# State-space scan: the accumulation of y moves from GpSimd to the Vector engine, with its semaphores renumbered

A Trainium2 kernel in raw Bass, reviewed for correctness before it was run.

## The reference

~~~python
import numpy as np
import jax
import jax.numpy as jnp
def _softmax(x, axis=-1):
    return jax.nn.softmax(x, axis=axis)
def _gelu(x):
    return jax.nn.gelu(x, approximate=True)
def _silu(x):
    return jax.nn.silu(x)
def _sigmoid(x):
    return jax.nn.sigmoid(x)
def _layernorm(x, axis=-1, eps=1e-05):
    m = jnp.mean(x, axis=axis, keepdims=True)
    v = jnp.var(x, axis=axis, keepdims=True)
    return (x - m) / jnp.sqrt(v + eps)
def _scatter_add(tgt, idx, src, axis=0):
    return tgt.at[idx].add(src)
def _segment_sum(src, seg, n):
    return jax.ops.segment_sum(src, seg, n)
kernel_name = 'mk_decoder_preln_d1_seqx_r8_d7a0a1'
def setup_inputs(seed: int=0):
    np.random.seed(seed)
    _w = jnp.asarray
    def _rec_inputs():
        import jax
        import jax.numpy as jnp
        _rk = jax.random.key(seed)
        x = 7.22e-05 + 1 * jax.random.normal(jax.random.fold_in(_rk, 1), (8, 128, 512), jnp.float32)
        _lenS = 128 - jax.random.randint(jax.random.fold_in(_rk, 7), (8,), 0, max(1, 128 // 4) + 1, jnp.int32)
        _lenS2 = 128 - jax.random.randint(jax.random.fold_in(_rk, 8), (8,), 0, max(1, 128 // 4) + 1, jnp.int32)
        _ctx_4096P = jax.random.normal(jax.random.fold_in(_rk, 11), (8, 16, 512), jnp.float32)
        _ctx_4096c = jax.random.dirichlet(jax.random.fold_in(_rk, 511), 0.3 * jnp.ones((16,), jnp.float32), (8, 128))
        _ctx_4096t = jnp.einsum('bsk,bkd->bsd', _ctx_4096c, _ctx_4096P)
        _ctx_4096t = _ctx_4096t * jax.lax.rsqrt(jnp.mean(jnp.square(_ctx_4096t)) + 1e-12) * 0.953939
        ctx_4096 = 4.13588e-05 + 0.999923 * (_ctx_4096t + 0.3 * jax.random.normal(jax.random.fold_in(_rk, 611), (8, 128, 512), jnp.float32))
        _validS = jnp.arange(128)[None, :] < _lenS[:, None]
        _validS2 = jnp.arange(128)[None, :] < _lenS2[:, None]
        _causal = jnp.tril(jnp.ones((128, 128), dtype=bool))
        mask_BxSxS2_bk0 = jnp.logical_not(jnp.broadcast_to(_validS2[:, None, :], (8, 128, 128)))
        return (x, ctx_4096, mask_BxSxS2_bk0)
    x, ctx_4096, mask_BxSxS2_bk0 = _rec_inputs()
    def _L0_attn_setup():
        import jax, jax.numpy as jnp
        import numpy as np
        import math
        D_MODEL = 256
        D_STATE = 16
        EXPAND = 2
        D_INNER = D_MODEL * EXPAND
        DT_RANK = math.ceil(D_MODEL / 16)
        BATCH, SEQ_LEN = (2, 64)
        key = jax.random.key(seed)
        ks = jax.random.split(key, 6)
        x = jax.random.normal(ks[0], (BATCH, SEQ_LEN, D_INNER), dtype=jnp.float32)
        A_log = jnp.log(jax.random.uniform(ks[1], (D_INNER, D_STATE), minval=0.5, maxval=16.0, dtype=jnp.float32))
        D = jnp.ones((D_INNER,), dtype=jnp.float32)
        x_proj_w = 0.02 * jax.random.normal(ks[2], (DT_RANK + 2 * D_STATE, D_INNER), dtype=jnp.float32)
        dt_init_std = DT_RANK ** (-0.5)
        dt_proj_w = jax.random.uniform(ks[3], (D_INNER, DT_RANK), minval=-dt_init_std, maxval=dt_init_std, dtype=jnp.float32)
        dt = jnp.exp(jax.random.uniform(ks[4], (D_INNER,), dtype=jnp.float32) * (math.log(0.1) - math.log(0.001)) + math.log(0.001))
        dt = jnp.clip(dt, 0.0001, None)
        dt_proj_b = dt + jnp.log(-jnp.expm1(-dt))
        return {'x': x, 'A_log': A_log, 'D': D, 'x_proj_w': x_proj_w, 'dt_proj_w': dt_proj_w, 'dt_proj_b': dt_proj_b}
    _L0_attn_all = _L0_attn_setup()
    _L0_attn_in = {k: v for k, v in _L0_attn_all.items() if k in ('A_log', 'D', 'x_proj_w', 'dt_proj_w', 'dt_proj_b')}
    del _L0_attn_all
    def _L0_xattn_setup():
        import jax, jax.numpy as jnp
        import numpy as np
        B, LQ, LK, D, H, DH = (2, 128, 128, 512, 32, 128)
        EPS = 1e-05
        def _rmsnorm(x, weight):
            var = jnp.mean(jnp.square(x), axis=-1, keepdims=True)
            return x * jax.lax.rsqrt(var + EPS) * weight
        key = jax.random.key(seed)
        ks = jax.random.split(key, 8)
        scale = 0.02
        return {'hidden_states': jax.random.normal(ks[0], (B, LQ, D), jnp.float32), 'key_value_states': jax.random.normal(ks[1], (B, LK, D), jnp.float32), 'attention_mask': jax.random.randint(ks[2], (B, LQ, LK), 0, 2) > 0, 'position_bias': jax.random.normal(ks[3], (H, LQ, LK), jnp.float32), 'ln_weight': jnp.ones((D,), jnp.float32), 'w_q': jax.random.normal(ks[4], (H * DH, D), jnp.float32) * scale, 'w_k': jax.random.normal(ks[5], (H * DH, D), jnp.float32) * scale, 'w_v': jax.random.normal(ks[6], (H * DH, D), jnp.float32) * scale, 'w_out': jax.random.normal(ks[7], (D, H * DH), jnp.float32) * scale}
    _L0_xattn_all = _L0_xattn_setup()
    _L0_xattn_in = {k: v for k, v in _L0_xattn_all.items() if k in ('position_bias', 'ln_weight', 'w_q', 'w_k', 'w_v', 'w_out')}
    del _L0_xattn_all
    def _L0_ffn_setup():
        import jax, jax.numpy as jnp
        import numpy as np
        B_SZ, S, D_IN, D_OUT = (4, 512, 512, 512)
        E, R = (16, 16)
        key = jax.random.key(seed)
        ks = jax.random.split(key, 6)
        x = jax.random.normal(ks[0], (B_SZ, S, D_IN), dtype=jnp.float32)
        W = jax.random.normal(ks[1], (D_OUT, D_IN), dtype=jnp.float32) * (1.0 / np.sqrt(D_IN))
        b = jax.random.normal(ks[2], (D_OUT,), dtype=jnp.float32) * 0.01
        A = jax.random.normal(ks[3], (E, R, D_IN), dtype=jnp.float32) * (1.0 / np.sqrt(D_IN))
        Bw = jax.random.normal(ks[4], (E, D_OUT, R), dtype=jnp.float32) * (1.0 / np.sqrt(R))
        probs = jax.random.uniform(ks[5], (E,), dtype=jnp.float32)
        probs = probs / jnp.sum(probs)
        return {'x': x, 'W': W, 'b': b, 'A': A, 'B': Bw, 'probs': probs}
    _L0_ffn_all = _L0_ffn_setup()
    _L0_ffn_in = {k: v for k, v in _L0_ffn_all.items() if k in ('W', 'b', 'A', 'B', 'probs')}
    del _L0_ffn_all
    return {'x': x, 'ctx_4096': ctx_4096, 'mask_BxSxS2_bk0': mask_BxSxS2_bk0, 'L0_attn_A_log': _L0_attn_in['A_log'], 'L0_attn_D': _L0_attn_in['D'], 'L0_attn_x_proj_w': _L0_attn_in['x_proj_w'], 'L0_attn_dt_proj_w': _L0_attn_in['dt_proj_w'], 'L0_attn_dt_proj_b': _L0_attn_in['dt_proj_b'], 'L0_xattn_position_bias': _L0_xattn_in['position_bias'], 'L0_xattn_ln_weight': _L0_xattn_in['ln_weight'], 'L0_xattn_w_q': _L0_xattn_in['w_q'], 'L0_xattn_w_k': _L0_xattn_in['w_k'], 'L0_xattn_w_v': _L0_xattn_in['w_v'], 'L0_xattn_w_out': _L0_xattn_in['w_out'], 'L0_ffn_W': _L0_ffn_in['W'], 'L0_ffn_b': _L0_ffn_in['b'], 'L0_ffn_A': _L0_ffn_in['A'], 'L0_ffn_B': _L0_ffn_in['B'], 'L0_ffn_probs': _L0_ffn_in['probs']}
def reference(x, ctx_4096, mask_BxSxS2_bk0, L0_attn_A_log, L0_attn_D, L0_attn_x_proj_w, L0_attn_dt_proj_w, L0_attn_dt_proj_b, L0_xattn_position_bias, L0_xattn_ln_weight, L0_xattn_w_q, L0_xattn_w_k, L0_xattn_w_v, L0_xattn_w_out, L0_ffn_W, L0_ffn_b, L0_ffn_A, L0_ffn_B, L0_ffn_probs):
    import jax
    import jax.numpy as jnp
    def _L0_attn_ref(x, A_log, D, x_proj_w, dt_proj_w, dt_proj_b):
        import jax, jax.numpy as jnp
        import numpy as np
        import math
        D_MODEL = 256
        D_STATE = 16
        EXPAND = 2
        D_INNER = D_MODEL * EXPAND
        DT_RANK = math.ceil(D_MODEL / 16)
        BATCH, SEQ_LEN = (2, 64)
        A = -jnp.exp(A_log)
        xp = jnp.einsum('bld,rd->blr', x, x_proj_w)
        dt_in = xp[..., :DT_RANK]
        B = xp[..., DT_RANK:DT_RANK + D_STATE]
        C = xp[..., DT_RANK + D_STATE:]
        dt = jax.nn.softplus(jnp.einsum('blr,dr->bld', dt_in, dt_proj_w) + dt_proj_b)
        dA = jnp.exp(dt[..., None] * A)
        dBx = dt[..., None] * B[:, :, None, :] * x[..., None]
        def step(h, inp):
            dA_t, dBx_t, C_t = inp
            h = dA_t * h + dBx_t
            y = jnp.einsum('bdn,bn->bd', h, C_t)
            return (h, y)
        h0 = jnp.zeros((x.shape[0], D_INNER, D_STATE), dtype=x.dtype)
        _, ys = jax.lax.scan(step, h0, (jnp.moveaxis(dA, 1, 0), jnp.moveaxis(dBx, 1, 0), jnp.moveaxis(C, 1, 0)))
        y = jnp.moveaxis(ys, 0, 1) + D * x
        return y
    def _L0_xattn_ref(hidden_states, key_value_states, attention_mask, position_bias, ln_weight, w_q, w_k, w_v, w_out):
        import jax, jax.numpy as jnp
        import numpy as np
        B, LQ, LK, D, H, DH = (2, 128, 128, 512, 32, 128)
        EPS = 1e-05
        def _rmsnorm(x, weight):
            var = jnp.mean(jnp.square(x), axis=-1, keepdims=True)
            return x * jax.lax.rsqrt(var + EPS) * weight
        x = _rmsnorm(hidden_states, ln_weight)
        b, lq, _ = x.shape
        lk = key_value_states.shape[1]
        h_q = (x @ w_q.T).reshape(b, lq, H, DH)
        h_k = (key_value_states @ w_k.T).reshape(b, lk, H, DH)
        h_v = (key_value_states @ w_v.T).reshape(b, lk, H, DH)
        score = jnp.einsum('bqhd,bkhd->bhqk', h_q, h_k)
        score = score + position_bias[None]
        m = attention_mask[:, None]
        score = jnp.where(m, score, -jnp.inf)
        score = jax.nn.softmax(score, axis=-1)
        score = jnp.where(m, score, 0.0)
        attn = jnp.einsum('bhqk,bkhd->bqhd', score, h_v).reshape(b, lq, H * DH)
        out = attn @ w_out.T
        return hidden_states + out
    def _L0_ffn_ref(x, W, b, A, B, probs):
        import jax, jax.numpy as jnp
        import numpy as np
        B_SZ, S, D_IN, D_OUT = (4, 512, 512, 512)
        E, R = (16, 16)
        out = jnp.einsum('bsd,od->bso', x, W) + b
        h = jnp.einsum('bsd,erd->bser', x, A)
        contrib = jnp.einsum('bser,e,eor->bso', h, probs, B)
        return out + contrib
    x = x + _L0_attn_ref(_layernorm(x, axis=-1), L0_attn_A_log, L0_attn_D, L0_attn_x_proj_w, L0_attn_dt_proj_w, L0_attn_dt_proj_b)
    x = x + _L0_xattn_ref(_layernorm(x, axis=-1), ctx_4096, mask_BxSxS2_bk0, L0_xattn_position_bias, L0_xattn_ln_weight, L0_xattn_w_q, L0_xattn_w_k, L0_xattn_w_v, L0_xattn_w_out)
    x = x + _L0_ffn_ref(_layernorm(x, axis=-1), L0_ffn_W, L0_ffn_b, L0_ffn_A, L0_ffn_B, L0_ffn_probs)
    return x
_drawn_inputs = setup_inputs
def setup_inputs(seed=0):
    import zlib
    import numpy as np
    out = dict(_drawn_inputs(seed))
    spreads = {'L0_attn_D': (1.0, 0.2), 'L0_xattn_ln_weight': (1.0, 0.6)}
    factors = {'L0_attn_A_log': 5.424,
     'L0_attn_x_proj_w': 2.738,
     'L0_attn_dt_proj_w': 8.0,
     'L0_attn_dt_proj_b': 3.828,
     'L0_ffn_b': 29.916,
     'L0_ffn_probs': 3.138}
    for name, (base, spread) in spreads.items():
        noise = np.random.default_rng([zlib.crc32(name.encode()), seed]).standard_normal(out[name].shape)
        drawn = base * np.exp(spread * noise) if base else spread * noise
        out[name] = jnp.asarray(drawn.astype(out[name].dtype))
    for name, factor in factors.items():
        out[name] = (out[name] * factor).astype(out[name].dtype)
    return out
~~~

## The kernel before

This version passed the check below.

Parts that the change does not touch are left out, as marked.

~~~python
from contextlib import ExitStack
import concourse.bass as bass
from concourse import mybir
F32 = mybir.dt.float32
F32R = mybir.dt.float32r
BF16 = mybir.dt.bfloat16
U8 = mybir.dt.uint8
ALU = mybir.AluOpType
ACT = mybir.ActivationFunctionType
AX_X = mybir.AxisListType.X
P = 128
B = 8
S = 128
D = 512
C = D // P
T = B * S
H = 32
N = 16
R = 16
RX = R + 2 * N
G = 4
NG = H // G
HB = B // 2
HT = HB * S
KP = 2 * G
STEPS = 2 * H
TRI = 3
SCANS = N // TRI
REST = N - TRI * SCANS
J = TRI * C
E = 16
ER = E * 16 // P
WARM = 24
V_LN2 = 4
K_LN2 = 2
KZ = 5
EPS = 1e-5
MASKED = -1e30
def decoder_layer(nc, a):
    k_dram = nc.dram_tensor("k_scratch", (STEPS, P, HT), F32, kind="Internal").ap()
    v_dram = nc.dram_tensor("v_scratch", (STEPS, P, HT), F32, kind="Internal").ap()
    xp_dram = nc.dram_tensor("xp_scratch", (2, N, T), F32, kind="Internal").ap()
    v_dram_g = v_dram.rearrange("(q h) p x -> q p h x", h=G)
    with ExitStack() as whole:
        def sb(stack, name, shape, dt=F32, side="left"):
            return stack.enter_context(nc.sbuf_tensor(name, shape, dt, side=side))
        acc = whole.enter_context(nc.psum_tensor("acc", [P, 4, 512], F32))
        misc = whole.enter_context(nc.psum_tensor("misc", [P, 4, 512], F32))
# ... lines 49 to 59 left out
        with ExitStack() as low:
            ctx_hi = sb(low, "ctx_hi", [P, C, T], F32R, "right")
            ctx_lo = sb(low, "ctx_lo", [P, C, T], F32R, "right")
            wraw = sb(low, "wraw", [P, C, G * P], F32, "right")
            wk_hi = sb(low, "wk_hi", [P, C, G * P], F32R, "right")
            wk_lo = sb(low, "wk_lo", [P, C, G * P], F32R, "right")
            wv_hi = sb(low, "wv_hi", [P, C, G * P], F32R, "right")
            wv_lo = sb(low, "wv_lo", [P, C, G * P], F32R, "right")
# ... lines 68 to 80 left out
        with ExitStack() as scan:
# ... lines 82 to 87 left out
            negA = sb(scan, "negA", [P, C, N])
            dskip = sb(scan, "dskip", [P, C])
            dtb = sb(scan, "dtb", [P, C])
            xpw = sb(scan, "xpw", [P, C, RX])
# ... lines 92 to 97 left out
        wq_hi = [sb(whole, f"wq_hi{i}", [P, C, P], F32R) for i in pair]
        wq_lo = [sb(whole, f"wq_lo{i}", [P, C, P], F32R) for i in pair]
        wo_raw = [sb(whole, f"wo_raw{i}", [P, D]) for i in pair]
        wo_hi = [sb(whole, f"wo_hi{i}", [P, D], F32R) for i in pair]
        wo_lo = [sb(whole, f"wo_lo{i}", [P, D], F32R) for i in pair]
        k_sb = [sb(whole, f"k_sb{i}", [P, HT]) for i in pair]
        v_sb = [sb(whole, f"v_sb{i}", [P, HB, P]) for i in pair]
        q_sb = [sb(whole, f"q_sb{i}", [P, HT]) for i in pair]
        prob = [sb(whole, f"prob{i}", [P, HB, S]) for i in pair]
        pt_sb = [sb(whole, f"pt_sb{i}", [P, HB, S]) for i in pair]
        bias = [sb(whole, f"bias{i}", [P, S]) for i in pair]
        bm = [sb(whole, f"bm{i}", [P, HB, S]) for i in pair]
        negm = [sb(whole, f"negm{i}", [P, HB]) for i in pair]
        psum = [sb(whole, f"psum{i}", [P, HB]) for i in pair]
        rec = [sb(whole, f"rec{i}", [P, HB]) for i in pair]
        ot_hi = [sb(whole, f"ot_hi{i}", [P, HT], F32R) for i in pair]
        ot_lo = [sb(whole, f"ot_lo{i}", [P, HT], F32R) for i in pair]
        w_tok = w[:, :, :].rearrange("p c (h d) -> p (c h) d", d=D)
        xp_sb = base[:, 0:2, :].rearrange("p h t -> p (h t)")
        ctx_raw = base[:, :, :].rearrange("p (c h) t -> p c (h t)", c=C)
        def sem(name):
            return whole.enter_context(nc.semaphore(name))
        x_in = [sem(f"x_in{i}") for i in range(2)]
        ctx_in = [sem(f"ctx_in{i}") for i in range(C)]
        params_in, x_again, wraw_in = sem("params_in"), sem("x_again"), sem("wraw_in")
        k_stored = [sem(f"k_stored{i}") for i in range(2)]
        v_stored = [sem(f"v_stored{i}") for i in range(2)]
        xp_stored = sem("xp_stored")
        bc_in = [sem(f"bc_in{i}") for i in range(TRI)]
        wq_in = [sem(f"wq_in{i}") for i in pair]
        wo_in = [sem(f"wo_in{i}") for i in pair]
        kb_in = [sem(f"kb_in{i}") for i in pair]
        v_in = [sem(f"v_in{i}") for i in pair]
        ffn_in, out_stored = sem("ffn_in"), sem("out_stored")
        ident_set, ident_done, mask_done = sem("ident_set"), sem("ident_done"), sem("mask_done")
        ctx_hi_done, ctx_lo_done = sem("ctx_hi_done"), sem("ctx_lo_done")
        wk_hi_0, wk_lo_0 = sem("wk_hi_0"), sem("wk_lo_0")
        w_hi_done, w_lo_done = sem("w_hi_done"), sem("w_lo_done")
        k_done, k_evac, v_done, v_evac = sem("k_done"), sem("k_evac"), sem("v_done"), sem("v_evac")
        ln_var, ln_log, ln_exp = sem("ln_var"), sem("ln_log"), sem("ln_exp")
        ln1_done = sem("ln1_done")
        xt_ps, xt_evac, xp_ps, xp_evac, dt_ps = sem("xt_ps"), sem("xt_evac"), sem("xp_ps"), sem("xp_evac"), sem("dt_ps")
        sp_max, sp_abs, sp_exp = sem("sp_max"), sem("sp_abs"), sem("sp_exp")
        sp_log, sp_rest, sp_done, u_done = sem("sp_log"), sem("sp_rest"), sem("sp_done"), sem("u_done")
        a_exp, a_neg = sem("a_exp"), sem("a_neg")
        y_ready, da_free, da_ready = sem("y_ready"), sem("da_free"), sem("da_ready")
        dbx_done, prod_done = sem("dbx_done"), sem("prod_done")
        yt_ps, x1_done, zn_done, zt_ps = sem("yt_ps"), sem("x1_done"), sem("zn_done"), sem("zt_ps")
        z_hi_done, z_lo_done = sem("z_hi_done"), sem("z_lo_done")
        wq_hi_done, wq_lo_done = sem("wq_hi_done"), sem("wq_lo_done")
        wo_hi_done, wo_lo_done = sem("wo_hi_done"), sem("wo_lo_done")
        q_done, q_evac, s_done, sb_done = sem("q_done"), sem("q_evac"), sem("s_done"), sem("sb_done")
        bm_done = sem("bm_done")
        mx_done, exp_done, rec_done, recv_done = sem("mx_done"), sem("exp_done"), sem("rec_done"), sem("recv_done")
        p_ready, t_done, pt_evac, pv_done = sem("p_ready"), sem("t_done"), sem("pt_evac"), sem("pv_done")
        ot_hi_done, ot_lo_done, o_done, x2_done = sem("ot_hi_done"), sem("ot_lo_done"), sem("o_done"), sem("x2_done")
        eb_done, weff_ps, weff_sum = sem("eb_done"), sem("weff_ps"), sem("weff_sum")
        weff_hi_done, weff_lo_done = sem("weff_hi_done"), sem("weff_lo_done")
        ln3_done, bias_added, zf_ps = sem("ln3_done"), sem("bias_added"), sem("zf_ps")
        zf_hi_done, zf_lo_done, f_done, out_ready = sem("zf_hi_done"), sem("zf_lo_done"), sem("f_done"), sem("out_ready")
        dve_chain = sem("dve_chain")
        block = whole.enter_context(nc.Block())
        def pipeline(eng, step, behind=lambda g: None):
            for g in range(4):
                step(g, g, 0)
                behind(g)
            with eng.Fori(2, H // 2 - 1) as i:
                for p in pair:
                    step(2 * i + p, p, 0)
            for g in range(H - 2, H + 4):
                step(g, g, g // H)
            with eng.Fori(H // 2 + 2, H - 1) as i:
                for p in pair:
                    step(2 * i + p, p, 1)
            for g in range(STEPS - 2, STEPS + 3):
                step(g, g, 1)
        def known(g):
            return isinstance(g, int)
        def runs(g):
            return not known(g) or 0 <= g < STEPS
        def in_count(g, p, n):
            return n * (g // 2 + 1) if known(g) else n // 2 * (g - p) + n
        @block.sync
        def _(sp):
            for c in range(C):
                sp.dma_start(wraw[:, c], a["wk"][0][:, c]).then_inc(ctx_in[c], 16)
                sp.dma_start(ctx_raw[:, c], a["ctxT"][:, c]).then_inc(ctx_in[c], 16)
            for i in range(2):
                sp.dma_start(w_tok[:, HB * i:HB * (i + 1)],
                             a["x"][HB * i:HB * (i + 1)].rearrange("b t d -> t b d")).then_inc(x_in[i], 16)
            for dst, src in ((negA, "A_log"), (dskip, "D"), (dtb, "dt_b"), (xpw, "xp_w"), (dtw, "dt_w"), (lnw, "ln_w")):
                sp.dma_start(dst[:], a[src]).then_inc(params_in, 16)
            sp.dma_start(maskraw[:], a["mask"].rearrange("b q k -> q b k")).then_inc(params_in, 16)
# ... lines 191 to 193 left out
            def v_store(g, q):
                sp.wait_ge(v_evac, B * g + 2 * q + 2)
                sp.dma_start(v_dram_g[NG * (q // 2) + g, :, :, 2 * P * (q % 2):2 * P * (q % 2 + 1)],
                             vst[q % 2][:, :, :, :].rearrange("p h b d -> p h (b d)")).then_inc(v_stored[q % 2], 16)
            def load_w(w_of_group, c):
# ... lines 199 to 227 left out
            def load_kb(g, h, p):
                sp.dma_start(k_sb[p][:], k_dram[g]).then_inc(kb_in[p], 16)
                sp.dma_start(bias[p][:], a["pbias"][h]).then_inc(kb_in[p], 16)
            k_group(NG - 2, True)
            sp.wait_ge(prod_done, C * N)
            for g in range(2):
                load_wq(g, g)
            v_group(NG - 2, True)
            k_group(NG - 1, False)
            v_store(NG - 1, 0)
            for i in range(2):
                sp.wait_ge(k_stored[i], 16 * KP // 2 * NG)
            sp.wait_ge(v_stored[1], 16 * 2 * (NG - 1))
            sp.wait_ge(v_stored[0], 16 * 2 * (NG - 1) + 16)
            sp.wait_ge(yt_ps, B)
            load_kb(0, 0, 0)
# ... lines 244 to 261 left out
            def behind(g):
                if g == 0:
                    v_store(NG - 1, 1)
                if g == 1:
                    v_store(NG - 1, 2)
                if g == 2:
                    v_store(NG - 1, 3)
                    for i in range(2):
                        sp.wait_ge(v_stored[i], 16 * 2 * NG)
                    sp.wait_ge(v_done, B * NG)
                    sp.dma_start(ffn_w[:], a["ffn_w"]).then_inc(ffn_in, 16)
                if g == 3:
# ... lines 274 to 284 left out
        def _(pe):
# ... lines 286 to 289 left out
            def k_part(j, bank, c):
                hd, half = slice(j // 2 * P, (j // 2 + 1) * P), slice(j % 2 * HT, (j % 2 + 1) * HT)
                return three(acc[:, bank], wk_hi[:, c, hd], wk_lo[:, c, hd], ctx_hi[:, c, half], ctx_lo[:, c, half],
                             c == 0, c == C - 1)
            def k_sum(g, j):
# ... lines 295 to 309 left out
            for c in range(C):
                pe.wait_ge(ctx_hi_done, c + 1)
                for j in range(4):
                    w_part, m_part = slice(j // 2 * P, (j // 2 + 1) * P), slice(j % 2 * HT, (j % 2 + 1) * HT)
                    pe.matmul(acc[:, j], wk_hi[:, c, w_part], ctx_hi[:, c, m_part], start=(c == 0), stop=False)
                pe.wait_ge(ctx_lo_done, c + 1)
                pe.wait_ge(wk_lo_0, c + 1)
                for j in range(4):
                    w_part, m_part = slice(j // 2 * P, (j // 2 + 1) * P), slice(j % 2 * HT, (j % 2 + 1) * HT)
                    pe.matmul(acc[:, j], wk_hi[:, c, w_part], ctx_lo[:, c, m_part], start=False, stop=False)
                    mm = pe.matmul(acc[:, j], wk_lo[:, c, w_part], ctx_hi[:, c, m_part], start=False, stop=(c == C - 1))
                    if c == C - 1:
                        mm.then_inc(k_done, 1)
# ... lines 323 to 340 left out
                    mm = pe.transpose(misc[:, 2 * min(c, 1) + b // HB, b % HB * S:(b % HB + 1) * S],
                                      w_tok[:, b, c * P:(c + 1) * P], ident[:])
                mm.then_inc(xt_ps, 1)
            def x_proj(c):
                pe.wait_ge(xt_evac, c + 1)
                for half in range(2):
                    mm = pe.matmul(misc[0:RX, half], xpw[:, c], y[:, c, half * HT:(half + 1) * HT],
                                   start=(c == 0), stop=(c == C - 1))
                if c == C - 1:
                    mm.then_inc(xp_ps, 1)
            k_sum_0(4)
            k_sum_0(5)
            x_chunk(0)
            x_chunk(1)
            k_sum_0(6)
            x_chunk(2)
            pe.wait_ge(params_in, 16 * 7)
            x_proj(0)
            x_proj(1)
            x_chunk(3)
            x_proj(2)
            x_proj(3)
            k_sum_0(7)
            pe.wait_ge(w_lo_done, 1)
            v_sum(0, 0, True)
            pe.wait_ge(xp_evac, 1)
            for c in range(2):
                dt_proj(c)
            v_sum(0, 1, True)
            for c in range(2, C):
                dt_proj(c)
            for b in range(2, B):
                v_sum(0, b, True)
            def k_group(g, js):
                pe.wait_ge(w_lo_done, 2 * g)
                for j in js:
                    k_sum(g, j)
            def v_group(g, bs=range(B)):
                pe.wait_ge(w_lo_done, 2 * g + 1)
                for b in bs:
                    v_sum(g, b)
            with pe.Fori(1, SCANS + 1) as g:
                k_group(g, range(KP))
                v_group(g)
            k_group(NG - 2, range(KP))
            pe.wait_ge(y_ready, C * N + C)
            for b in range(B):
                if b >= 4:
                    pe.wait_ge(x1_done, b - 3)
                for c in range(C):
                    mm = pe.transpose(misc[:, b % 4, c * P:(c + 1) * P], y[:, c, b * S:(b + 1) * S], ident[:])
                mm.then_inc(yt_ps, 1)
            v_group(NG - 2)
            k_group(NG - 1, range(KZ))
            for c in range(C):
                if c >= 2:
                    pe.wait_ge(z_lo_done, c - 1)
                for b in range(B):
                    if c == 0:
                        pe.wait_ge(zn_done, b + 1)
                    mm = pe.transpose(misc[:, 2 * (c % 2) + b // HB, b % HB * S:(b % HB + 1) * S],
                                      w_tok[:, b, c * P:(c + 1) * P], ident[:])
                mm.then_inc(zt_ps, 1)
                if KZ + c < KP:
                    k_sum(NG - 1, KZ + c)
                else:
                    v_group(NG - 1, [KZ + c - KP])
            v_group(NG - 1, range(KZ + C - KP, 2))
            pe.wait_ge(z_lo_done, C)
            def weff_sum_of(c):
                if c == 0:
                    pe.wait_ge(eb_done, ER)
                    pe.wait_ge(q_evac, STEPS)
                else:
                    pe.wait_ge(weff_sum, c)
                for e in range(ER):
                    mm = pe.matmul(psQ, ea_sb[:, e, c * P:(c + 1) * P], eb_sb[:, e], start=(e == 0), stop=(e == ER - 1))
                mm.then_inc(weff_ps, 1)
            def f_input(half, *free):
                bank = acc if half else misc
                for c in range(C):
                    pe.wait_ge(*free[c])
                    for b in range(HB):
                        if c == 0:
                            pe.wait_ge(ln3_done, half * HB + b + 1)
                        mm = pe.transpose(bank[:, c, b * S:(b + 1) * S], xn[:, half * HB + b, c * P:(c + 1) * P], ident[:])
                    mm.then_inc(zf_ps, 1)
            def step(g, par, half):
                p = par % 2
                if known(g) and STEPS <= g <= STEPS + 1:
                    weff_sum_of(2 * (g - STEPS))
# ... lines 432 to 460 left out
                if runs(g - 3):
                    h = (g - 3) % H if known(g) else 1
                    q = 1 - p
                    if known(g) and g == 3:
                        pe.wait_ge(k_evac, KP * NG)
                        pe.wait_ge(v_evac, B * NG)
                    pe.wait_ge(ot_lo_done, g - 2)
                    pe.wait_ge(wo_lo_done, g - 2)
# ... lines 469 to 483 left out
            def behind(g):
                if g <= 2:
                    v_group(NG - 1, range(2 * g + 2, 2 * g + 4))
            pipeline(pe, step, behind)
            for half in range(2):
# ... lines 489 to 503 left out
        def _(act):
# ... lines 505 to 531 left out
            def group(g, states, bc_loads):
                steps = [(t, c) for t in range(states) for c in range(C)]
                copies = [(k_copy, j) for j in range(KP)] + [(v_copy, b) for b in range(B)]
                for i, (copy, j) in enumerate(copies):
# ... lines 536 to 538 left out
                    if i == KP:
                        act.wait_ge(k_done, KP * g + KP)
                        split_w(2 * g + 2, wk_hi)
                    if known(g) and g == SCANS + 1 and i == KP + V_LN2:
                        inverse_root(2, slice(0, B))
                    if i % 4 != 3 and steps:
                        t, c = steps.pop(0)
                        dA_exp(g, t, c)
                        if c == C - 1 and t < bc_loads:
                            load_bc(TRI * (g - 1) + t + 2, (t + 2) % TRI)
                    copy(g, j)
            for c in range(C):
                act.wait_ge(ctx_in[c], 32)
                act.activation(wk_hi[:, c], wraw[:, c], ACT.Copy).then_inc(wk_hi_0, 1)
                act.activation(ctx_hi[:, c], ctx_raw[:, c], ACT.Copy).then_inc(ctx_hi_done, 1)
            act.wait_ge(ident_done, 1)
# ... lines 555 to 579 left out
            k_copy(0, 7, True)
            split_w(2, wk_hi)
            v_copy(0, 0, True)
            def softplus_exp(c):
# ... lines 584 to 610 left out
            group(SCANS, TRI, TRI - 1)
            group(SCANS + 1, REST, 0)
            g = NG - 1
            act.wait_ge(v_done, B * g)
            split_w(2 * g + 1, wv_hi)
# ... lines 616 to 675 left out
            def behind(g):
                if g <= 2:
                    for b in range(2 * g + 2, 2 * g + 4):
                        v_copy(NG - 1, b)
            pipeline(act, step, behind)
            high_weff(range(3, C))
# ... lines 682 to 689 left out
        def _(dve):
# ... lines 691 to 702 left out
            def refine(n, part):
                dve.wait_ge(ln_exp, n)
                link(dve.tensor_tensor(tmp8[:, part], rstd[:, part], rstd[:, part], ALU.mult))
                link(dve.tensor_tensor(tmp8[:, part], tmp8[:, part], var[:, part], ALU.mult))
                link(dve.tensor_scalar(tmp8[:, part], tmp8[:, part], -0.5, 1.5, ALU.mult, ALU.add))
                link(dve.tensor_tensor(rstd[:, part], rstd[:, part], tmp8[:, part], ALU.mult))
            def norm(out, tile, b):
                return dve.tensor_scalar(out, tile, mv[:, b, 0:1], rstd[:, b:b + 1], ALU.subtract, ALU.mult)
            for c in range(C):
                dve.wait_ge(ctx_hi_done, c + 1)
                dve.tensor_tensor(ctx_lo[:, c], ctx_raw[:, c], ctx_hi[:, c].bitcast(F32), ALU.subtract).then_inc(ctx_lo_done, 1)
            everyone = slice(0, B)
            for i in range(2):
                dve.wait_ge(x_in[i], 16)
                moments(w_tok, range(HB * i, HB * (i + 1)))
            dve.tensor_scalar(var[:], mv[:, :, 1], EPS, None, ALU.add).then_inc(ln_var, 1)
            refine(1, everyone)
            for b in range(B):
                norm(w_tok[:, b], w_tok[:, b], b).then_inc(ln1_done, 1)
            dve.wait_ge(params_in, 16 * 7)
            dve.tensor_scalar(maskadd[:], maskraw[:], 1.0, -MASKED, ALU.subtract, ALU.mult).then_inc(mask_done, 1)
            dve.tensor_reduce(anykey[:], maskraw[:], AX_X, ALU.max).then_inc(mask_done, 1)
            def softplus_max(c):
                dve.wait_ge(dt_ps, c + 1)
                dve.tensor_scalar(dt_[:, c].rearrange("p (h t) -> p h t", t=HT), misc[:, 2 * (c % 2):2 * (c % 2) + 2],
                                  dtb[:, c:c + 1], 0.0, ALU.add, ALU.max).then_inc(sp_max, 1)
            def rest_of_one(c):
                e, v = w[:, c], v_tile[c]
                dve.wait_ge(sp_exp, c + 1)
                link(dve.tensor_scalar(v, e, 1.0, -1.0, ALU.add, ALU.add))
                dve.tensor_tensor(v, e, v, ALU.subtract).then_inc(sp_rest, 1)
            def softplus_sum(c):
                v = v_tile[c]
                dve.wait_ge(sp_rest, c + 1)
                dve.wait_ge(sp_log, c + 1)
                link(dve.tensor_tensor(v, v, u[:, c], ALU.add))
                dve.tensor_tensor(dt_[:, c], dt_[:, c], v, ALU.add).then_inc(sp_done, 1)
            v_tile = [dA[c][:, :, :].rearrange("p b s -> p (b s)") for c in range(2)] + [bc[2][:, c] for c in range(2)]
            softplus_max(0)
            softplus_max(1)
            rest_of_one(0)
            softplus_max(2)
            rest_of_one(1)
            softplus_max(3)
            rest_of_one(2)
            rest_of_one(3)
            for c in range(C):
                softplus_sum(c)
                if c < 2:
                    dve.wait_ge(sp_done, c + 1)
                    dve.memset(dA[c][:, :, 0:1], 0.0).then_inc(da_free, 1)
            def dbx(g, t, c):
                j = J * (g - 1) + C * t + c
                dve.wait_ge(y_ready, j + 1)
                if c == 0:
                    dve.wait_ge(bc_in[t], 16 * g)
                dve.tensor_tensor(w[:, c], u[:, c], bc[t][:, 0], ALU.mult).then_inc(dbx_done, 1)
            def scan_step(g, t, c):
                j = J * (g - 1) + C * t + c
                dve.wait_ge(dbx_done, j + 1)
                dve.wait_ge(da_ready, j + 1)
                dve.tensor_tensor_scan(w[:, c], dA[c % 2][:, :, :].rearrange("p b s -> p (b s)"), w[:, c], 0.0,
                                       ALU.mult, ALU.add).then_inc(da_free, 1)
            def times_c(g, t, c):
                j = J * (g - 1) + C * t + c
                dve.wait_ge(da_free, j + 3)
                dve.tensor_tensor(w[:, c], w[:, c], bc[t][:, 1], ALU.mult).then_inc(prod_done, 1)
            def states(g, count):
                steps = [(g, t, c) for t in range(count) for c in range(C)]
                dbx(*steps[0])
                for i, now in enumerate(steps):
                    if i + 1 < len(steps):
                        dbx(*steps[i + 1])
                    if i:
                        times_c(*steps[i - 1])
                    scan_step(*now)
                times_c(*steps[-1])
            with dve.Fori(1, SCANS + 1) as g:
                states(g, TRI)
            states(SCANS + 1, REST)
            dve.wait_ge(x_again, 16)
            for b in range(B):
                dve.wait_ge(yt_ps, b + 1)
                dve.tensor_tensor(base[:, b], base[:, b], misc[:, b % 4], ALU.add).then_inc(x1_done, 1)
            dve.wait_ge(x1_done, B)
            moments(base, range(B))
            dve.tensor_scalar(var[:], mv[:, :, 1], EPS, None, ALU.add).then_inc(ln_var, 1)
            refine(2, everyone)
            for b in range(B):
                last = norm(w_tok[:, b], base[:, b], b)
            link(last)
            moments(w_tok, range(B))
            link(dve.tensor_tensor(tmp8[:], mv[:, :, 0], mv[:, :, 0], ALU.mult))
            link(dve.tensor_tensor(tmp8[:], tmp8[:], mv[:, :, 1], ALU.add))
            dve.tensor_scalar(var[:], tmp8[:], EPS, None, ALU.add).then_inc(ln_var, 1)
            for b in range(B):
                last = dve.tensor_tensor(base[:, b], base[:, b], w_tok[:, b], ALU.add)
            link(last)
            refine(3, everyone)
            for b in range(B):
                dve.tensor_scalar(w_tok[:, b], w_tok[:, b], rstd[:, b:b + 1], None, ALU.mult).then_inc(zn_done, 1)
            for c in range(C):
                dve.wait_ge(z_hi_done, c + 1)
                dve.scalar_tensor_tensor(z_lo[:, c].rearrange("p (h t) -> p h t", t=HT), misc[:, 2 * (c % 2):2 * (c % 2) + 2],
                                         lnw[:, c:c + 1], z_hi[:, c].bitcast(F32).rearrange("p (h t) -> p h t", t=HT),
                                         ALU.mult, ALU.subtract).then_inc(z_lo_done, 1)
            def step(g, par, half):
                p = par % 2
                if runs(g - 2):
                    sh = (g - 2) // H if known(g) else half
                    dve.wait_ge(exp_done, g - 1)
                    dve.reciprocal(rec[p][:], psum[p][:]).then_inc(rec_done, 1)
                    dve.wait_ge(rec_done, g - 1)
                    dve.tensor_tensor(rec[p][:], rec[p][:], anykey[:, sh * HB:(sh + 1) * HB], ALU.mult).then_inc(recv_done, 1)
                    dve.wait_ge(recv_done, g - 1)
                    dve.tensor_tensor(prob[p][:], prob[p][:], rec[p][:, :].unsqueeze(2).to_broadcast([P, HB, S]),
                                      ALU.mult).then_inc(p_ready, 1)
                    if known(g) and g >= STEPS:
                        sum_weff(2 * (g - STEPS))
                    dve.wait_ge(t_done, g - 1)
                    if not known(g) or g > 3:
                        dve.wait_ge(pv_done, g - 3)
                    dve.tensor_copy(pt_sb[p][:, :, :].rearrange("p b q -> p (b q)"), psT).then_inc(pt_evac, 1)
                if runs(g - 1):
# ... lines 827 to 829 left out
                    if not known(g) or g > 2:
                        dve.wait_ge(t_done, g - 2)
                    dve.tensor_tensor(prob[q][:], psS.rearrange("p (b k) -> p b k", k=S), bm[q][:], ALU.add).then_inc(sb_done, 1)
                    dve.wait_ge(sb_done, g)
                    dve.tensor_reduce(negm[q][:], prob[q][:], AX_X, ALU.max, negate=True).then_inc(mx_done, 1)
# ... lines 835 to 850 left out
            def add_sums(half):
                dve.wait_ge(o_done, (half + 1) * H)
                for b in range(HB):
                    dve.tensor_tensor(base[:, half * HB + b], base[:, half * HB + b], acc[:, b], ALU.add).then_inc(x2_done, 1)
            def sum_weff(c):
                dve.wait_ge(weff_ps, c + 1)
                dve.tensor_tensor(ffn_w[:, c], ffn_w[:, c], psQ, ALU.add).then_inc(weff_sum, 1)
            def low_weff(cs):
                for c in cs:
                    dve.wait_ge(weff_hi_done, c + 1)
                    dve.tensor_tensor(weff_lo[:, c], ffn_w[:, c], weff_hi[:, c].bitcast(F32), ALU.subtract).then_inc(weff_lo_done, 1)
            def moments_3(half):
                part = slice(half * HB, (half + 1) * HB)
                dve.wait_ge(x2_done, (half + 1) * HB)
                moments(base, range(half * HB, (half + 1) * HB))
                dve.tensor_scalar(var[:, part], mv[:, part, 1], EPS, None, ALU.add).then_inc(ln_var, 1)
            def norm_3(bs):
                if bs[0] % HB == 0:
                    refine(4 + bs[0] // HB, slice(bs[0], bs[0] + HB))
                for b in bs:
                    norm(xn[:, b], base[:, b], b).then_inc(ln3_done, 1)
            def f_split(half):
                bank = acc if half else misc
                for c in range(C):
                    dve.wait_ge(zf_hi_done, C * half + c + 1)
                    dve.tensor_tensor(zf_lo[:, c, half * HT:(half + 1) * HT], bank[:, c],
                                      zf_hi[:, c, half * HT:(half + 1) * HT].bitcast(F32), ALU.subtract).then_inc(zf_lo_done, 1)
            def finish(bs):
                for b in bs:
                    dve.wait_ge(bias_added, b + 1)
                    dve.wait_ge(f_done, b + 1)
                    dve.tensor_tensor(base[:, b], base[:, b], misc[:, b % HB], ALU.add).then_inc(out_ready, 1)
            pipeline(dve, step)
            low_weff(range(2, C))
            f_split(0)
            add_sums(1)
            moments_3(1)
            norm_3(range(HB, B))
            finish(range(2))
            f_split(1)
            finish(range(2, B))
        @block.gpsimd
        def _(pool):
            pool.memset(ident[:], 0.0).then_inc(ident_set, 1)
            pool.wait_ge(ident_set, 1)
            pool.affine_select(out=ident[:], in_=ident[:], compare_op=ALU.not_equal, fill=1.0, base=0,
                               pattern=[[-1, P]], channel_multiplier=1).then_inc(ident_done, 1)
            for c in range(C):
                pool.wait_ge(wk_hi_0, c + 1)
                pool.tensor_tensor(wk_lo[:, c], wraw[:, c], wk_hi[:, c].bitcast(F32), ALU.subtract).then_inc(wk_lo_0, 1)
            def low_w(m, hi, lo):
                pool.wait_ge(w_hi_done, m)
                pool.tensor_tensor(lo[:], wraw[:], hi[:].bitcast(F32), ALU.subtract).then_inc(w_lo_done, 1)
            def add_y(g, t, c):
                j = J * (g - 1) + C * t + c
                pool.wait_ge(prod_done, j + 1)
                pool.tensor_tensor(y[:, c], y[:, c], w[:, c], ALU.add).then_inc(y_ready, 1)
            def y_start(c):
                pool.wait_ge(sp_done, c + 1)
                pool.tensor_tensor(u[:, c], dt_[:, c], y[:, c], ALU.mult).then_inc(u_done, 1)
                pool.wait_ge(u_done, c + 1)
                pool.tensor_scalar(y[:, c], y[:, c], dskip[:, c:c + 1], 1.0, ALU.mult, ALU.mult).then_inc(y_ready, 1)
            low_w(1, wv_hi, wv_lo)
            low_w(2, wk_hi, wk_lo)
            pool.wait_ge(params_in, 16 * 7)
            for c in range(C):
                y_start(c)
            with pool.Fori(1, SCANS + 1) as g:
                low_w(2 * g + 1, wv_hi, wv_lo)
                for i in range(J):
                    if i == J // 2:
                        low_w(2 * g + 2, wk_hi, wk_lo)
                    add_y(g, i // C, i % C)
            low_w(2 * NG - 3, wv_hi, wv_lo)
            for c in range(C * REST):
                add_y(NG - 2, c // C, c % C)
            low_w(2 * NG - 2, wk_hi, wk_lo)
            low_w(2 * NG - 1, wv_hi, wv_lo)
            def low_wq(g, p):
                pool.wait_ge(wq_hi_done, g + 1)
                pool.tensor_tensor(wq_lo[p][:], wq_raw[p][:], wq_hi[p][:].bitcast(F32), ALU.subtract).then_inc(wq_lo_done, 1)
            low_wq(0, 0)
            def step(g, par, half):
                p = par % 2
                if runs(g) and runs(g + 1):
                    low_wq(g + 1, 1 - p)
                if runs(g):
                    sh = g // H if known(g) else half
                    if known(g) and g == 0:
                        pool.wait_ge(mask_done, 1)
                    pool.wait_ge(kb_in[p], in_count(g, p, 32))
                    if not known(g) or g >= 2:
                        pool.wait_ge(sb_done, g - 1)
                    pool.tensor_tensor(bm[p][:], bias[p][:, :].unsqueeze(1).to_broadcast([P, HB, S]),
                                       maskadd[:, sh * HB:(sh + 1) * HB], ALU.add).then_inc(bm_done, 1)
                if runs(g - 2):
                    pool.wait_ge(wo_hi_done, g - 1)
                    pool.tensor_tensor(wo_lo[p][:], wo_raw[p][:], wo_hi[p][:].bitcast(F32), ALU.subtract).then_inc(wo_lo_done, 1)
            def step_and_tail(g, par, half):
                step(g, par, half)
                if known(g) and g == H:
                    pool.wait_ge(ffn_in, 16 * 6)
                    for e in range(ER):
                        pool.tensor_scalar(eb_sb[:, e], eb_sb[:, e], eprob[:, e:e + 1], 1.0, ALU.mult, ALU.mult).then_inc(eb_done, 1)
                if known(g) and STEPS <= g <= STEPS + 1:
                    add_bias(0, range(2 * (g - STEPS), 2 * (g - STEPS) + 2))
            def add_bias(half, bs):
                pool.wait_ge(ln3_done, (half + 1) * HB)
                for b in bs:
                    b += half * HB
                    pool.tensor_tensor(base[:, b], base[:, b], ffn_b[:], ALU.add).then_inc(bias_added, 1)
            pipeline(pool, step_and_tail)
            add_bias(1, range(HB))
def kernel(**inputs):
    import numpy as np
    import concourse.bacc as bacc
    from concourse.bass_utils import run_bass_kernel_spmd as run
    x = np.asarray(inputs["x"])
    def chunks(m):
        m = np.asarray(m)
        return m.reshape(m.shape[0] // P, P, -1).transpose(1, 0, 2)
# ... lines 972 to 997 left out
    for name, v in arrays.items():
        v = np.ascontiguousarray(v)
        given[f"in_{name}"] = v
        a[name] = nc.dram_tensor(f"in_{name}", v.shape, mybir.dt.from_np(v.dtype), kind="ExternalInput").ap()
    a["out"] = nc.dram_tensor("out_x", x.shape, F32, kind="ExternalOutput").ap()
# ... lines 1003 to 1006 left out
~~~

## The change

The running sum `y += w` of the selective scan moves out of the GpSimd stream into the Vector stream, behind the multiply by C that produces its operand. This removes a Vector–GpSimd round trip for every state and channel chunk, and leaves GpSimd only the low halves of the weight splits during the scan. A new semaphore `y0_done` tells the Vector engine that `u` and the initial `D*x` term are in place. `y_ready` then counts only the 64 accumulations, which the transposes on the Tensor engine wait for.

~~~diff
--- before.py
+++ after.py
@@ -139,8 +139,9 @@
         xt_ps, xt_evac, xp_ps, xp_evac, dt_ps = sem("xt_ps"), sem("xt_evac"), sem("xp_ps"), sem("xp_evac"), sem("dt_ps")
         sp_max, sp_abs, sp_exp = sem("sp_max"), sem("sp_abs"), sem("sp_exp")
         sp_log, sp_rest, sp_done, u_done = sem("sp_log"), sem("sp_rest"), sem("sp_done"), sem("u_done")
         a_exp, a_neg = sem("a_exp"), sem("a_neg")
+        y0_done = sem("y0_done")
         y_ready, da_free, da_ready = sem("y_ready"), sem("da_free"), sem("da_ready")
         dbx_done, prod_done = sem("dbx_done"), sem("prod_done")
         yt_ps, x1_done, zn_done, zt_ps = sem("yt_ps"), sem("x1_done"), sem("zn_done"), sem("zt_ps")
         z_hi_done, z_lo_done = sem("z_hi_done"), sem("z_lo_done")
@@ -382,9 +383,9 @@
             with pe.Fori(1, SCANS + 1) as g:
                 k_group(g, range(KP))
                 v_group(g)
             k_group(NG - 2, range(KP))
-            pe.wait_ge(y_ready, C * N + C)
+            pe.wait_ge(y_ready, C * N)
             for b in range(B):
                 if b >= 4:
                     pe.wait_ge(x1_done, b - 3)
                 for c in range(C):
@@ -751,10 +752,8 @@
                 if c < 2:
                     dve.wait_ge(sp_done, c + 1)
                     dve.memset(dA[c][:, :, 0:1], 0.0).then_inc(da_free, 1)
             def dbx(g, t, c):
-                j = J * (g - 1) + C * t + c
-                dve.wait_ge(y_ready, j + 1)
                 if c == 0:
                     dve.wait_ge(bc_in[t], 16 * g)
                 dve.tensor_tensor(w[:, c], u[:, c], bc[t][:, 0], ALU.mult).then_inc(dbx_done, 1)
             def scan_step(g, t, c):
@@ -766,8 +765,12 @@
             def times_c(g, t, c):
                 j = J * (g - 1) + C * t + c
                 dve.wait_ge(da_free, j + 3)
                 dve.tensor_tensor(w[:, c], w[:, c], bc[t][:, 1], ALU.mult).then_inc(prod_done, 1)
+            def add_y(g, t, c):
+                j = J * (g - 1) + C * t + c
+                dve.wait_ge(prod_done, j + 1)
+                dve.tensor_tensor(y[:, c], y[:, c], w[:, c], ALU.add).then_inc(y_ready, 1)
             def states(g, count):
                 steps = [(g, t, c) for t in range(count) for c in range(C)]
                 dbx(*steps[0])
                 for i, now in enumerate(steps):
@@ -775,9 +778,13 @@
                         dbx(*steps[i + 1])
                     if i:
                         times_c(*steps[i - 1])
                     scan_step(*now)
+                    if i:
+                        add_y(*steps[i - 1])
                 times_c(*steps[-1])
+                add_y(*steps[-1])
+            dve.wait_ge(y0_done, C)
             with dve.Fori(1, SCANS + 1) as g:
                 states(g, TRI)
             states(SCANS + 1, REST)
             dve.wait_ge(x_again, 16)
@@ -900,31 +907,22 @@
                 pool.tensor_tensor(wk_lo[:, c], wraw[:, c], wk_hi[:, c].bitcast(F32), ALU.subtract).then_inc(wk_lo_0, 1)
             def low_w(m, hi, lo):
                 pool.wait_ge(w_hi_done, m)
                 pool.tensor_tensor(lo[:], wraw[:], hi[:].bitcast(F32), ALU.subtract).then_inc(w_lo_done, 1)
-            def add_y(g, t, c):
-                j = J * (g - 1) + C * t + c
-                pool.wait_ge(prod_done, j + 1)
-                pool.tensor_tensor(y[:, c], y[:, c], w[:, c], ALU.add).then_inc(y_ready, 1)
             def y_start(c):
                 pool.wait_ge(sp_done, c + 1)
                 pool.tensor_tensor(u[:, c], dt_[:, c], y[:, c], ALU.mult).then_inc(u_done, 1)
                 pool.wait_ge(u_done, c + 1)
-                pool.tensor_scalar(y[:, c], y[:, c], dskip[:, c:c + 1], 1.0, ALU.mult, ALU.mult).then_inc(y_ready, 1)
+                pool.tensor_scalar(y[:, c], y[:, c], dskip[:, c:c + 1], 1.0, ALU.mult, ALU.mult).then_inc(y0_done, 1)
             low_w(1, wv_hi, wv_lo)
             low_w(2, wk_hi, wk_lo)
             pool.wait_ge(params_in, 16 * 7)
             for c in range(C):
                 y_start(c)
             with pool.Fori(1, SCANS + 1) as g:
                 low_w(2 * g + 1, wv_hi, wv_lo)
-                for i in range(J):
-                    if i == J // 2:
-                        low_w(2 * g + 2, wk_hi, wk_lo)
-                    add_y(g, i // C, i % C)
+                low_w(2 * g + 2, wk_hi, wk_lo)
             low_w(2 * NG - 3, wv_hi, wv_lo)
-            for c in range(C * REST):
-                add_y(NG - 2, c // C, c % C)
             low_w(2 * NG - 2, wk_hi, wk_lo)
             low_w(2 * NG - 1, wv_hi, wv_lo)
             def low_wq(g, p):
                 pool.wait_ge(wq_hi_done, g + 1)
~~~

## The check

The check is the build for the chip, then a run in the instruction-level simulator with its race detector on. The run must end, and the outputs must be finite and agree with the reference within bounds. The ways it can end:

A. it passes
B. a data race: two accesses to the same memory (SBUF, PSUM or DRAM) that nothing orders, a PSUM bank conflict among them
C. a semaphore race: a wait that different increments can meet, or an increment or clear that is not ordered with a wait and can change what the wait sees
D. deadlock or hang: instructions wait on each other for ever, whether the build finds the cycle, the simulator stops, or the run times out
E. NaN or inf turns up in an output or on the way
F. wrong values: finite, but they differ from the reference by more than the check allows
G. a read of memory that was never written or still holds another tile's data, or an access out of bounds
H. the build refuses the kernel: no space, an operand or instruction that the hardware rules do not allow, or a check of the builder such as low-precision accumulation
I. the chip stops the program with an error

## The review, before the run

**Counts.** `C = 4`, `N = 16`, `TRI = 3`, `SCANS = 5`, `REST = 1`, `J = 12`. The loop runs `states(g, TRI)` for g = 1..5, giving j = 0..59. `states(SCANS + 1, REST)` gives j = 60..63. Each `states` call issues `add_y` for every step: inside the loop for i ≥ 1, and once after it. `y_ready` therefore ends at 64, and `pe.wait_ge(y_ready, C * N)` asks for 64. `y0_done` receives 4 increments from `y_start`, against `dve.wait_ge(y0_done, C)`. Each of the two semaphores has one incrementing engine.

**The removed wait in `dbx`.** `y_ready >= j+1` ordered three things.
- `u[:, c]` being ready. `y0_done` now covers this. The `u` multiply precedes the scaling of `y` on GpSimd, with a `u_done` wait between them.
- `w[:, c]` being free before `dbx(j)` overwrites it. Its last reader is `add_y(j-4)`, now on the same engine at trip i = j-3, while `dbx(j)` is issued at trip j-1. Between them, `add_y(j-3)` waits for `prod_done >= j-2`, met by `times_c(j-3)`. That instruction follows `add_y(j-4)` in the stream.
- The previous sum into `y[:, c]`, treated next.

**`y[:, c]` read-modify-write.** `add_y(j)` needs the result of `add_y(j-4)`, and no explicit wait on `y_ready` remains on the Vector engine. Its wait is `prod_done >= j+1`, met by `times_c(j)`, which is later in program order than `add_y(j-4)`. Completion of a later Vector instruction must therefore imply completion of earlier ones. The passing version already relies on this: `link(last)` after the `norm` loop covers all eight `w_tok[:, b]` writes through the last one alone.

**Group boundary.** The stream ends a group with `times_c(11)`, `add_y(11)`, then `dbx(12)`, `dbx(13)`, `scan(12)`, `dbx(14)`, `times_c(12)`, `scan(13)`, `add_y(12)`, `dbx(15)`.
- `add_y(11)` waits for `times_c(11)`, which follows `add_y(10)`. The overwrites by `dbx(12)`, `dbx(13)` and `dbx(14)` are closed.
- `dbx(15)` overwrites `w[:, 3]`, read by `add_y(11)`. `times_c(12)` first waits for `da_free >= 15`. With two memsets, that value is `scan(12)`, which follows `add_y(11)`. Closed.

**In-place chain in `w`.** `dbx_done`, `da_free >= j+3` and `prod_done` still order `dbx`, scan, multiply and sum. Inside a group, `add_y(j)` comes after `scan(j+1)`, which touches another chunk.

**Deadlock.** The new front wait needs all four `y_start` calls. Those need `w_hi_done` 1 and 2, the parameters, and `sp_done` up to 4. All four `softplus_sum` calls precede the wait in the Vector stream. During the scan the Vector engine waits only for its own earlier instructions, `da_ready` and `bc_in`.

**GpSimd running ahead.** `low_w` still covers m = 1..15 in order: 1 and 2, then 3..12 in the loop, then 13, 14 and 15. Overwriting `wk_lo` is guarded by `w_hi_done`; the split for m = 2g+2 follows `act.wait_ge(k_done, KP * g + KP)`. The visible last wv split waits for `v_done`. The removed sums were not what protected these buffers.

**Memory reused after the scan.** `load_wq` waits for `prod_done` 64. Only `add_y(63)` may remain then, touching `w[:, 3]` and `y[:, 3]`; the old GpSimd sum could be pending at the same point. Anything reusing `y` must already follow the transposes, and those follow `y_ready` 64. `w_tok` is rewritten after `yt_ps`, hence after every sum.

**Rest.** The operands and the order of the fp32 sums are unchanged. Shapes match at [128, 1024], and both inputs start at the same partition. About 104 semaphores are in use, below the 256 on the core, of which some are reserved. GpSimd's initial write to `y` reaches the Tensor engine through `y0_done` and `y_ready`.

**Least trust.** The unlisted Scalar and Sync lines, such as the body of `load_bc`, deserve the least trust. A wait there on the old `y_ready` numbering, offset by 4, would be late or never met. Both operands of a `bc` tile are consumed once `prod_done` arrives, so `prod_done` is the natural guard. Next comes the implicit ordering of `y` through `prod_done`.

Chances: A 0.92, B 0.03, C 0.01, D 0.02, E 0.003, F 0.007, G 0.003, H 0.005, I 0.002.

Forecast: A

## The result

The version passed the check. It also gave the right result on a Trainium2 chip.

## An earlier try

An earlier version of this change failed with a semaphore race:

~~~text
SemaphoreRace: DVE (I-3706) waits for semaphore $158 y_ready >= 4, which can be met by Pool (I-4423) (incremented it to 4) and also by DVE (I-3702) (incremented it to 5): on hardware the wait may pass after either.
~~~

From that version to this one:

~~~diff
--- before.py
+++ after.py
@@ -134,18 +134,19 @@
         wk_hi_0, wk_lo_0 = sem("wk_hi_0"), sem("wk_lo_0")
         w_hi_done, w_lo_done = sem("w_hi_done"), sem("w_lo_done")
         k_done, k_evac, v_done, v_evac = sem("k_done"), sem("k_evac"), sem("v_done"), sem("v_evac")
         ln_var, ln_log, ln_exp = sem("ln_var"), sem("ln_log"), sem("ln_exp")
         ln1_done = sem("ln1_done")
         xt_ps, xt_evac, xp_ps, xp_evac, dt_ps = sem("xt_ps"), sem("xt_evac"), sem("xp_ps"), sem("xp_evac"), sem("dt_ps")
         sp_max, sp_abs, sp_exp = sem("sp_max"), sem("sp_abs"), sem("sp_exp")
         sp_log, sp_rest, sp_done, u_done = sem("sp_log"), sem("sp_rest"), sem("sp_done"), sem("u_done")
         a_exp, a_neg = sem("a_exp"), sem("a_neg")
+        y0_done = sem("y0_done")
         y_ready, da_free, da_ready = sem("y_ready"), sem("da_free"), sem("da_ready")
         dbx_done, prod_done = sem("dbx_done"), sem("prod_done")
         yt_ps, x1_done, zn_done, zt_ps = sem("yt_ps"), sem("x1_done"), sem("zn_done"), sem("zt_ps")
         z_hi_done, z_lo_done = sem("z_hi_done"), sem("z_lo_done")
         wq_hi_done, wq_lo_done = sem("wq_hi_done"), sem("wq_lo_done")
         wo_hi_done, wo_lo_done = sem("wo_hi_done"), sem("wo_lo_done")
         q_done, q_evac, s_done, sb_done = sem("q_done"), sem("q_evac"), sem("s_done"), sem("sb_done")
         bm_done = sem("bm_done")
         mx_done, exp_done, rec_done, recv_done = sem("mx_done"), sem("exp_done"), sem("rec_done"), sem("recv_done")
@@ -377,19 +378,19 @@
                     k_sum(g, j)
             def v_group(g, bs=range(B)):
                 pe.wait_ge(w_lo_done, 2 * g + 1)
                 for b in bs:
                     v_sum(g, b)
             with pe.Fori(1, SCANS + 1) as g:
                 k_group(g, range(KP))
                 v_group(g)
             k_group(NG - 2, range(KP))
-            pe.wait_ge(y_ready, C * N + C)
+            pe.wait_ge(y_ready, C * N)
             for b in range(B):
                 if b >= 4:
                     pe.wait_ge(x1_done, b - 3)
                 for c in range(C):
                     mm = pe.transpose(misc[:, b % 4, c * P:(c + 1) * P], y[:, c, b * S:(b + 1) * S], ident[:])
                 mm.then_inc(yt_ps, 1)
             v_group(NG - 2)
             k_group(NG - 1, range(KZ))
             for c in range(C):
@@ -746,20 +747,18 @@
             softplus_max(3)
             rest_of_one(2)
             rest_of_one(3)
             for c in range(C):
                 softplus_sum(c)
                 if c < 2:
                     dve.wait_ge(sp_done, c + 1)
                     dve.memset(dA[c][:, :, 0:1], 0.0).then_inc(da_free, 1)
             def dbx(g, t, c):
-                j = J * (g - 1) + C * t + c
-                dve.wait_ge(y_ready, j + 1)
                 if c == 0:
                     dve.wait_ge(bc_in[t], 16 * g)
                 dve.tensor_tensor(w[:, c], u[:, c], bc[t][:, 0], ALU.mult).then_inc(dbx_done, 1)
             def scan_step(g, t, c):
                 j = J * (g - 1) + C * t + c
                 dve.wait_ge(dbx_done, j + 1)
                 dve.wait_ge(da_ready, j + 1)
                 dve.tensor_tensor_scan(w[:, c], dA[c % 2][:, :, :].rearrange("p b s -> p (b s)"), w[:, c], 0.0,
                                        ALU.mult, ALU.add).then_inc(da_free, 1)
@@ -778,18 +777,19 @@
                     if i + 1 < len(steps):
                         dbx(*steps[i + 1])
                     if i:
                         times_c(*steps[i - 1])
                     scan_step(*now)
                     if i:
                         add_y(*steps[i - 1])
                 times_c(*steps[-1])
                 add_y(*steps[-1])
+            dve.wait_ge(y0_done, C)
             with dve.Fori(1, SCANS + 1) as g:
                 states(g, TRI)
             states(SCANS + 1, REST)
             dve.wait_ge(x_again, 16)
             for b in range(B):
                 dve.wait_ge(yt_ps, b + 1)
                 dve.tensor_tensor(base[:, b], base[:, b], misc[:, b % 4], ALU.add).then_inc(x1_done, 1)
             dve.wait_ge(x1_done, B)
             moments(base, range(B))
@@ -906,19 +906,19 @@
                 pool.wait_ge(wk_hi_0, c + 1)
                 pool.tensor_tensor(wk_lo[:, c], wraw[:, c], wk_hi[:, c].bitcast(F32), ALU.subtract).then_inc(wk_lo_0, 1)
             def low_w(m, hi, lo):
                 pool.wait_ge(w_hi_done, m)
                 pool.tensor_tensor(lo[:], wraw[:], hi[:].bitcast(F32), ALU.subtract).then_inc(w_lo_done, 1)
             def y_start(c):
                 pool.wait_ge(sp_done, c + 1)
                 pool.tensor_tensor(u[:, c], dt_[:, c], y[:, c], ALU.mult).then_inc(u_done, 1)
                 pool.wait_ge(u_done, c + 1)
-                pool.tensor_scalar(y[:, c], y[:, c], dskip[:, c:c + 1], 1.0, ALU.mult, ALU.mult).then_inc(y_ready, 1)
+                pool.tensor_scalar(y[:, c], y[:, c], dskip[:, c:c + 1], 1.0, ALU.mult, ALU.mult).then_inc(y0_done, 1)
             low_w(1, wv_hi, wv_lo)
             low_w(2, wk_hi, wk_lo)
             pool.wait_ge(params_in, 16 * 7)
             for c in range(C):
                 y_start(c)
             with pool.Fori(1, SCANS + 1) as g:
                 low_w(2 * g + 1, wv_hi, wv_lo)
                 low_w(2 * g + 2, wk_hi, wk_lo)
             low_w(2 * NG - 3, wv_hi, wv_lo)
~~~

## Which parts matter

Each of these was run through the same check:

- the change without its part at lines 386 to 386 (from `pe.wait_ge(y_ready, C * N + C)`) of the kernel before: deadlocked ("DeadlockException: Deadlock detected! / simulate(): machine quiescent with 55 timeline(s) still parked — deadlock: /   core 0 I-1240: parked on DeviceAcquire { device: Engine { engine: PE, component: WAIT_STAGE }, role: OTHER, parts: DeviceParts { mask: 65535, mode: 0 } }")
- the change without its part at lines 904 to 907 (from `def add_y(g, t, c):`) of the kernel before: passed the check

## Why

**One engine per semaphore.** The earlier try shows the risk that `y0_done` removes. It already summed `y` on the Vector engine, but GpSimd still counted its four initial writes on `y_ready`, and `dbx` still waited for `y_ready >= j + 1`. The race report names `y_ready >= 4`, which is `dbx` for j = 3.

In `states`, trip i = 1 ends with `add_y` of step 0, and trip i = 2 opens with `dbx` of step 3. Three GpSimd increments plus that one Vector increment also make 4. The wait could then pass before `y_start(3)` had formed `u[:, 3]`, the operand of that `dbx`.

In the passing version, of these two semaphores, GpSimd increments only `y0_done` and the Vector engine only `y_ready`. The line `dve.wait_ge(y0_done, C)` stands before the loop and asks for all four increments. It covers `u` as well, because each `y_start` forms `u[:, c]` and waits for `u_done` before scaling `y[:, c]`. In the printed lines nothing else orders the Vector engine's first reads of `u` and `y` after GpSimd's writes; a version without this wait was not run.

**The transposes' count.** The loop makes 5 × 12 sums and the last group 4, so `y_ready` ends at 64. `pe.wait_ge(y_ready, C * N)` asks for 64. With the old `C * N + C`, which is 68, the run deadlocked with PE parked.

The order fits. PE's wait stands before the transposes that raise `yt_ps`. The Vector engine, after its last sum, waits for `yt_ps` before the first addition into `base`. No further `y_ready` increment follows, so 68 is never reached.

**`w[:, c]` used again.** `dbx(j)` overwrites the chunk that `add_y(j-4)` read. Inside a group, `dbx(j)` is in trip j-1 and `add_y(j-4)` in trip j-3. Trip j-2 holds `times_c(j-3)`, then `add_y(j-3)`, whose wait `prod_done >= j-2` is met only once `times_c(j-3)` has finished. That instruction is behind `add_y(j-4)` in the same stream.

Across the first group boundary, `dbx(15)` comes after `times_c(12)`, which waits for `da_free >= 15`. The two memsets plus scans 0 to 12 make 15, and `scan(12)` stands behind `add_y(11)`.

**`y[:, c]` read again.** `add_y(j)` reads what `add_y(j-4)` wrote and has no wait on `y_ready`. Its own wait, `prod_done >= j+1`, is met by `times_c(j)`, which is later in the Vector queue. The Trainium skill's PSUM page calls the VectorE queue strict FIFO; that a later completion also stands for the earlier one is inferred from this. The race detector reported nothing here, so it accepted this.

**GpSimd's new freedom.** Without the sums, GpSimd runs `low_w` from the loop on with nothing between the calls. Each call still waits for `w_hi_done`, and m runs 1 to 15 without a gap. The Scalar engine's split into `wk_hi` for m = 2g + 2 is itself held by `act.wait_ge(k_done, KP * g + KP)`.

**What decides nothing.** Leaving GpSimd's old `def add_y` in place passed. With its calls gone it issues no instruction.

**Not settled.** The runs do not isolate the `dbx` overwrite or the implicit order on `y`; those rest on the code and on the clean race check. The bodies of `load_bc`, `dA_exp` and `link` lie in lines left out. Whether the change makes the kernel faster is not shown.

## On a chip

A simulator pass alone leaves open whether `add_y` would read a stale `y` on silicon: the Trainium skill's VectorE page says the pipeline flush does not make a same-engine read-after-write safe, and that a semaphore or one intervening Vector instruction removed the stale reads measured there. The code has several Vector instructions between two sums into one chunk and a `prod_done` wait behind them. The result was right on a Trainium2 chip, which supports this but is not a proof for every timing.

## The review in hindsight

The forecast was right. The deciding step was the count: "`y_ready` therefore ends at 64", together with "Each of the two semaphores has one incrementing engine." The earlier try failed on exactly the second property, and the run with `C * N + C` left in failed on the first.

The review worked out the overwrites of `w` trip by trip, across the group boundary too, and that reasoning agrees with the clean race check.

One real weakness is the support for the order on `y`. The review named the `prod_done` wait met by `times_c(j)`, but backed the in-order completion it needs with "`link(last)` after the `norm` loop", although the body of `link` is not shown. The strict FIFO Vector queue on the skill page is the more direct support. The one-engine property as stated was enough for this version; with a mixed `y_ready` and the old `dbx` wait, three GpSimd increments and `add_y` of step 0 already reach 4 before `u[:, 3]` need exist.

## What to carry to other kernels

When work moves from one engine to another, list every increment of its semaphore by engine. If both engines now raise it, a wait can be met by the wrong mix of increments, as the earlier try's race report shows; here the initial writes got a semaphore of their own, with a wait for it ahead of the loop. Then recount the final value against every remaining wait, since a wait left four too high deadlocked here. When a wait is removed, name each access it ordered and find the line that orders it now.
